# A change to a kernel

A Trainium2 kernel in Tile for eight cores. Each change is traced through the code before it is run; then its result is given, and at the end why.

## The inputs

From the reference program:

~~~python
kernel_name = 'mk_conv_seq_d4_conv_nhwc64_106bd7'
~~~

The reference program's inputs, by name, type and shape, before any split over the cores:

~~~text
x: bfloat16 [4, 64, 64, 64]
L0_conv_Wq: bfloat16 [64, 64]
L0_conv_bq: bfloat16 [64]
L0_conv_Wk: bfloat16 [64, 64]
L0_conv_bk: bfloat16 [64]
L0_conv_Wv: bfloat16 [64, 64]
L0_conv_bv: bfloat16 [64]
L0_conv_gamma: bfloat16 [1]
L1_conv_ln1_g: bfloat16 [64]
L1_conv_ln1_b: bfloat16 [64]
L1_conv_pw1_w: bfloat16 [64, 256]
L1_conv_pw1_b: bfloat16 [256]
L1_conv_dw_w: bfloat16 [3, 3, 1, 256]
L1_conv_dw_b: bfloat16 [256]
L1_conv_sca_w: bfloat16 [128, 128]
L1_conv_sca_b: bfloat16 [128]
L1_conv_pw2_w: bfloat16 [128, 64]
L1_conv_pw2_b: bfloat16 [64]
L1_conv_beta: bfloat16 [1, 1, 1, 64]
L1_conv_ln2_g: bfloat16 [64]
L1_conv_ln2_b: bfloat16 [64]
L1_conv_pw3_w: bfloat16 [64, 256]
L1_conv_pw3_b: bfloat16 [256]
L1_conv_pw4_w: bfloat16 [128, 64]
L1_conv_pw4_b: bfloat16 [64]
L1_conv_gamma: bfloat16 [1, 1, 1, 64]
L3_conv_g_W: bfloat16 [64, 32]
L3_conv_g_b: bfloat16 [32]
L3_conv_phi_W: bfloat16 [64, 32]
L3_conv_phi_b: bfloat16 [32]
L3_conv_theta_W: bfloat16 [64, 32]
L3_conv_theta_b: bfloat16 [32]
L3_conv_w_W: bfloat16 [32, 64]
L3_conv_w_b: bfloat16 [64]
L3_conv_gamma: bfloat16 [64]
L3_conv_beta: bfloat16 [64]
~~~

## The kernel

This version passes the check below. Parts that the changes do not touch are left out, as marked.

~~~python
import numpy as np
import ml_dtypes
import concourse.bass as bass
from concourse import mybir
F32 = mybir.dt.float32
BF = mybir.dt.bfloat16
AF = mybir.ActivationFunctionType
ALU = mybir.AluOpType
# ... lines 9 to 19 stand in the diff
    bf = ml_dtypes.bfloat16
    eye = np.eye(128, dtype=np.float32)
    C = np.eye(64, dtype=np.float32) - 1.0 / 64
    I64 = np.eye(64, dtype=np.float32)
    Z = np.zeros((64, 128), np.float32)
    IC = np.concatenate([I64, C], 1)
    ic = np.zeros((128, 2, 128), np.float32)
    ic[:64, 0] = IC
    ic[64:, 1] = IC
# ... lines 29 to 37 stand in the diff
    mk[7, 64:128, 5] = 0.0
    tap = np.ones((8, 10, 8, 64), np.float32)
# ... lines 40 to 56 left out
def kernel(tc, ins, outs):
    nc = tc.nc
    V, S, P, T = nc.vector, nc.scalar, nc.gpsimd, nc.tensor
# ... lines 60 to 62 left out
    c16_d = nc.inline_tensor(c16, name="c16t")
# ... lines 64 to 67 left out
    with ExitStack() as es:
        cp = es.enter_context(tc.sbuf_pool(name="cp", bufs=1))
        wp = es.enter_context(tc.sbuf_pool(name="wp", bufs=2))
        ep = es.enter_context(tc.sbuf_pool(name="ep", bufs=1))
        pp = es.enter_context(tc.psum_pool(name="pp", bufs=1))
        PID = {nc.sync: nc.sync.partition_id(), S: S.partition_id()}
        ppid = nc.gpsimd.partition_id()
        NE = 8
# ... lines 76 to 82 stand in the diff
            @property
            def t(s):
                return POOLS[s.kind][s.i][:]
            def f(s, *shape):
                a = s.t
                if len(shape) == 1:
                    return a[:, 0:shape[0]]
                n = int(np.prod(shape))
                names = "abcd"[:len(shape)]
                return a[:, 0:n].rearrange("p (%s) -> p %s" % (" ".join(names), " ".join(names)),
                                           **{c: v for c, v in zip(names, shape)})
            def h(s, *shape):
# ... lines 95 to 98 left out
                names = "abcd"[:len(shape)]
                return a[:, 0:n].rearrange("p (%s) -> p %s" % (" ".join(names), " ".join(names)),
                                           **{c: v for c, v in zip(names, shape)})
        class Node:
            pass
        nodes = []
        cur = {"prio": 0}
        def N(eng, cost, fn, deps=(), acq=(), rel=(), prio=None, lat=None, mode="f", at=0.0, cnt=None):
            n = Node()
            n.eng, n.cost, n.fn = eng, cost, fn
# ... lines 109 to 122 stand in the diff
                    w = n.rank + (0.0 if d.eng == n.eng and d.eng in "TS" else d.lat)
                    d.rank = max(getattr(d, "rank", 0.0), w)
            for n in nodes:
                n.prio = -n.rank
            rel_at = []
            eng_t = {}
            succ = {n.idx: [] for n in nodes}
            left = {}
            avail = {}
            for n in nodes:
# ... lines 133 to 142 left out
            order, t, done, pe_mode = [], t0, 0, [None]
            while done < len(nodes):
# ... lines 145 to 148 left out
                for e in cand:
# ... lines 150 to 152 left out
                    for n in cand[e]:
# ... lines 154 to 160 left out
                        key = n.prio
# ... lines 162 to 189 left out
                    order.append(n)
                    done += 1
                    progress = True
                if done == len(nodes):
# ... lines 194 to 196 left out
                assert nxt, "schedule is stuck"
                t = min(nxt)
            return order
# ... lines 200 to 222 stand in the diff
        P.dma_start(out=wqk[:, 1, :], in_=ins["L0_conv_Wk"][:, :])
        S.dma_start(out=idt[:], in_=c16_d[:, 0:128])
        P.dma_start(out=bq[:], in_=ins["L0_conv_bq"][:].unsqueeze(1))
        for hh in range(2):
            P.dma_start(out=wv[64 * hh:64 * hh + 64, :], in_=ins["L0_conv_Wv"][:, :])
        gam0 = ctile("gam0", [128, 1])
# ... lines 229 to 235 stand in the diff
        def ld(name, shape, pieces, eng=None, dt=BF):
            t = K[name] if name in K else ctile(name, shape, dt)
            for o, i in pieces(t):
                if eng is None:
                    N("P", 0.52, lambda o=o, i=i: P.dma_start(out=o, in_=i), prio=3)
                else:
                    eng.dma_start(out=o, in_=i)
            return t
        dww = ins["L1_conv_dw_w"]
        H2 = [slice(0, 64), slice(64, 128)]
# ... lines 246 to 256 left out
        for nm, w in (("mrow", 128), ("taps", 512)):
# ... lines 258 to 264 left out
        ld("scb", [128, 1], lambda t: [(t[:], L1("sca_b")[:].unsqueeze(1))])
# ... lines 266 to 268 left out
        ld("wl3", [128, 3, 32], lambda t: [(t[h, i, :], ins[f"L3_conv_{k}_W"][:, :]) for i, k in enumerate(("theta", "phi", "g")) for h in H2], nc.sync)
        ld("tb", [128, 1], lambda t: [(t[32 * g:32 * g + 32, :], ins["L3_conv_theta_b"][:].unsqueeze(1)) for g in range(4)])
        wwp16 = ctile("wwp16", [34, 64])
        V.memset(wwp16[:], 0.0)
# ... lines 273 to 279 stand in the diff
        xts = [ctile(f"xt{i}", [128, 32, 64]) for i in range(NB)]
        snds = [ctile("snd", [128, 33, 64])] * 2
        XHs = [ctile(f"XH{i}", [128, 9, 66]) for i in range(2)]
        atts = [ctile(f"att{i}", [128, 128]) for i in range(2)]
# ... lines 284 to 289 stand in the diff
        wtp = ctile("wtp", [128, 2, 128])
        wpg = ctile("wpg", [128, 2, 2, 32])
# ... lines 292 to 296 left out
            V.memset(agss[i][:, 128:264].rearrange("p (k f) -> p k f", k=4)[:, :, 32:33], 1.0)
        V.memset(ones[:], 1.0)
# ... lines 299 to 304 stand in the diff
                pt = s1.h(2, 64)
                for i in range(2):
                    T.transpose(pt[0:64, i, :], wqk[:, i, :], idb[0:64, 0:64])
            n = N("T", 0.3, f1, acq=[s1])
            def f2():
                wqkT = ctile("wqkT", [64, 2, 2, 64])
                V.tensor_copy(out=wqkT[:], in_=s1.h(2, 64)[0:64].unsqueeze(2).to_broadcast([64, 2, 2, 64]))
            n = N("V", 0.3, f2, [n], rel=[s1])
# ... lines 313 to 318 left out
            def f4():
                AA = ctile("AA", [128, 128])
                V.tensor_copy(out=AA[:], in_=s2.t[:, 0:128])
                for t in (wv, bv):
                    V.tensor_scalar(out=t[:], in0=t[:], scalar1=K["gam0"][:, 0:1], scalar2=None, op0=ALU.mult)
                bqk = ctile("bqk", [128, 1], F32)
                V.tensor_copy(out=bqk[:], in_=s2.t[:, 128:129])
            return N("V", 0.3, f4, [n], rel=[s2])
        def prep(b, qk, at):
            cur["prio"] = -0.3
            s = Slot("tp")
# ... lines 330 to 336 stand in the diff
                XO[b] = ctile(f"xo{b}", [128, 5, 64])
                V.tensor_copy(out=XO[b][:], in_=s.h(5, 64))
            n = N("V", 0.3, f, [n], rel=[s])
            def f():
                bcast(XT[b][:].rearrange("p (r a) h -> p r (a h)", r=8), XO[b][:, 0:4, :].rearrange("p a h -> p (a h)"))
            cps = [N("P", 0.4, f, [n], lat=2.0)]
            qn = []
            for par in range(2):
                s = Slot("tp")
# ... lines 346 to 370 left out
        def setup():
# ... lines 372 to 429 left out
            def go():
# ... lines 431 to 435 left out
                V.tensor_scalar(out=bm[:], in0=bm[:], scalar1=-1.0 / 64, scalar2=None, op0=ALU.mult)
                bcen = ctile("bcen", [128, 64], F32)
                V.tensor_scalar(out=bcen[:], in0=bf_[:, 0, :], scalar1=bm[:, 0:1], scalar2=None, op0=ALU.add)
                bx2 = ctile("bx2", [128, 64], F32)
                V.tensor_tensor(out=bx2[:], in0=bf_[:, 0, :], in1=bf_[:, 1, :], op=ALU.add)
            out_.append(N("V", 1.0, go, at=AT))
            def go():
                wl3 = g["wl3"]
                for hh in range(2):
# ... lines 445 to 451 stand in the diff
            return out_
        ED, S0, AGR, TH, X4, Y1 = {}, {}, {}, {}, {}, {}
        prev = {"T": None, "S": None}
# ... lines 455 to 461 stand in the diff
                S.activation(eview(), s.t, AF.Exp, **kw())
            m = N("S", cost, f, [n, prev["S"]], rel=[s], prio=0)
            prev["S"] = m
# ... lines 465 to 493 stand in the diff
        AG = [ctile(f"agr{b}", [128, 8, 264]) for b in range(NB)]
        MR = ctile("mr", [64, 8, 34], F32)
        CC = {}
        def open_main():
            CC["es"] = ExitStack()
            outs_ = [t[:] for t in xts + RCV + RM + GR + AG + [MR]]
            CC["cc"] = CC["es"].enter_context(tc.collective(replica_groups=G8, shared_outs=outs_, sems=len(outs_)))
            CC["sems"] = list(CC["cc"].sems)
# ... lines 502 to 508 stand in the diff
            inc = cc.remote_dma_broadcast_einops(dst, src, remote_sem=sem, **(kw or dict(repeat="R p f -> S p R f")))
            cc.wait_inc(sem, inc, acquire=[dst])
        def chain(eng, items, n):
            for c, f in items:
                n = N(eng, c, f, [n])
            return n
        def rsqrt(D, dst, v, n_, tag, n, mask=None):
            def a0():
                D["ri"] = wp.tile([128, n_], mybir.dt.int32, name="ri" + tag, bufs=3)
# ... lines 518 to 522 left out
            items = [(0.075, a0), (0.075, a1)]
# ... lines 524 to 536 left out
        def lnorm(D, s, view, n_, out_name, n, rel, mask=None, bias=None):
# ... lines 538 to 559 left out
        def tr2(D, src, dst, n):
            s = Slot("tp")
            def f():
                pt = s.h(2, 128)
                for p in range(2):
                    T.transpose(pt[:, p, :], D[src][:, 2 * p:2 * p + 2, :].rearrange("p a c -> p (a c)"), idb)
            n = N("T", 0.2, f, [n], acq=[s])
            def g():
                D[dst] = wp.tile([128, 2, 128], BF, name="tro", bufs=3)
                V.tensor_copy(out=D[dst][:], in_=s.h(2, 128))
            return N("V", 0.2, g, [n], rel=[s])
        def mid(b, p, setup_nodes):
            cur["prio"] = -1 + 0.1 * b
            D = {}
            snd = snds[b % 2]
            groups = AVG[b]
            n_vs, first = [None] * 4, [None] * 4
            evs = []
            for gi, g in enumerate(groups):
                gs = slice(g[0], g[-1] + 1)
# ... lines 580 to 586 stand in the diff
                def fr(gs=gs):
                    V.reciprocal(out=D["rs"][:, gs], in_=D["st"][:, gs])
                def fv(gs=gs, ng=ng):
                    V.tensor_tensor(out=D["vs"][:, gs, :], in0=VB[b][:, gs, :], in1=D["rs"][:, gs].unsqueeze(2).to_broadcast([128, ng, 64]), op=ALU.mult)
                n = N("V", 0.09, f, [exp_n[(0, b), 4 * g[-1] + 3], p["v"]])
                nv = chain("V", [(0.09, fr), (0.08 + 0.067 * ng, fv)], n)
                for k in range(4):
                    s = Slot("tp")
                    n = nv if k == 0 else n_last
                    for mt in g:
# ... lines 597 to 603 stand in the diff
                            V.tensor_copy(out=snd[:, 8 * k:8 * k + 8, :], in_=s.f(8, 64))
                            return
                        if gi:
                            V.tensor_tensor(out=snd[:, 8 * k:8 * k + 8, :], in0=s.f(8, 64), in1=snd[:, 8 * k:8 * k + 8, :], op=ALU.add)
# ... lines 608 to 611 left out
                    n = N("V", 0.62, f, [n, first[k]], rel=[s])
                    first[k] = n
            evs = first
            rcv = RCV[b]
            def f():
# ... lines 617 to 623 stand in the diff
                return f
            n = chain("V", [(0.73, tree(4)), (0.4, tree(2)), (0.23, tree(1))], n)
            def f():
                D["x1"] = wp.tile([128, 5, 64], BF, name="x1")
                V.tensor_tensor(out=D["x1"][:].rearrange("p a h -> p (a h)"), in0=rcv[:, 0, :], in1=XO[b][:].rearrange("p a h -> p (a h)"), op=ALU.add)
            n_x1 = n = N("V", 0.23, f, [n])
            s = Slot("tp")
            def f(s=s):
                xc1 = s.f(6, 64)
                for half in range(2):
                    for q in range(3):
                        T.matmul(xc1[H2[half], 2 * q:2 * q + 2, :], D["x1"][:, q + 2 * half, :], cb, start=True, stop=True)
# ... lines 636 to 638 left out
            def f(s=s):
                ptr = s.h(5, 128)
                for j in range(5):
                    T.transpose(ptr[:, j, :], D["xh"][:, j:j + 2, :].rearrange("p a c -> p (a c)"), idb)
            n_tr = n = N("T", 0.3, f, [n], acq=[s])
            XH = XHs[b % 2]
            def f(s=s):
                V.tensor_copy(out=XH[:, 0:4, 1:65], in_=s.h(5, 2, 64)[:, 0:4, 0, :])
            def g(s=s):
                V.tensor_copy(out=XH[:, 4:9, 1:65], in_=s.h(5, 2, 64)[:, 0:5, 1, :])
# ... lines 649 to 655 left out
                def f():
                    T.matmul(so[1].f(8, 64), K["wcL"][0:64, dh, :], XH[0:64, 0:8, dh:dh + 64], start=False, stop=False)
                    T.matmul(so[0].f(8, 64), K["wcL"][64:128, dh, :], XH[64:128, 1:9, dh:dh + 64], start=False, stop=False)
                return f
            def conv(o, w, off, dh):
                def f():
                    T.matmul(so[o].f(8, 64), K[w][:, dh, :], XH[:, off:off + 8, dh:dh + 64], start=False, stop=(dh == 2))
# ... lines 663 to 669 left out
            n1 = n
# ... lines 671 to 673 left out
            def f():
                D["y2s"] = wp.tile([128, 512], BF, name="y2s")
                V.tensor_copy(out=D["y2s"][:], in_=so[1].t)
            n1 = N("V", 0.6, f, [n1], rel=[so[1]])
            def f():
                D["Y"] = wp.tile([128, 512], BF, name="Y")
                D["ysum"] = wp.tile([128, 1], F32, name="ysum")
                V.scalar_tensor_tensor(out=D["Y"][:], in0=so[0].t, scalar=1.0, in1=D["y2s"][:], op0=ALU.mult, op1=ALU.mult, accum_out=D["ysum"][:])
            n = N("V", 0.65, f, [n0, n1], rel=[so[0]])
# ... lines 683 to 689 stand in the diff
                    V.tensor_reduce(out=D["mnb"][:], in_=D["rm"][:].rearrange("p r f -> p (r f)"), axis=AX.X, op=ALU.add)
            n = N("V", 0.1, f, [n])
            sx, sp = Slot("tp"), Slot("tp")
            def f():
                T.matmul(sp.t[:, 0:1], K["scw"][:], D["mnb"][:], start=True, stop=True)
            n = N("T", 0.06, f, [n], acq=[sp, sx])
# ... lines 696 to 705 left out
            def f():
                D["w2s"] = wp.tile([128, 128], BF, name="w2s")
                V.scalar_tensor_tensor(out=D["w2s"][:], in0=K["w2ic"][:], scalar=sp.t[:, 0:1], in1=K["w2b"][:], op0=ALU.mult, op1=ALU.add)
            n = N("V", 0.2, f, [n], rel=[sp])
            def f():
                for w in range(8):
                    T.matmul(sx.f(4, 128)[H2[w // 4], w % 4, :], D["Y"][:, 64 * w:64 * w + 64], D["w2s"][:], start=False, stop=True, skip_group_check=True)
# ... lines 713 to 715 left out
            def f():
                D["x2"] = wp.tile([128, 4, 64], F32, name="x2")
                V.tensor_tensor(out=D["x2"][:], in0=sx.f(4, 128)[:, :, 0:64], in1=K["bx2"][:].unsqueeze(1).to_broadcast([128, 4, 64]), op=ALU.add)
# ... lines 719 to 728 left out
            n1 = N("T", 0.29, pw3(1), [n], acq=[sz[1]])
            n0 = N("T", 0.29, pw3(0), [n1], acq=[sz[0]])
            def f():
                D["z2s"] = wp.tile([128, 512], BF, name="z2s")
                V.tensor_scalar(out=D["z2s"][:], in0=sz[1].t, scalar1=K["b3"][:, 1:2], scalar2=None, op0=ALU.add)
            n1 = N("V", 0.6, f, [n1], rel=[sz[1]])
            def f():
                D["Z"] = wp.tile([128, 512], BF, name="Z")
                V.scalar_tensor_tensor(out=D["Z"][:], in0=sz[0].t, scalar=K["b3"][:, 0:1], in1=D["z2s"][:], op0=ALU.add, op1=ALU.mult)
# ... lines 738 to 746 left out
            def f(s=s):
                D["x3"] = wp.tile([128, 4, 64], BF, name="x3")
                V.tensor_tensor(out=D["x3"][:], in0=s.f(4, 64), in1=D["x2"][:], op=ALU.add)
# ... lines 750 to 759 left out
            n = N("T", 0.25, f, [n], acq=[s])
            def f(s=s):
                D["gs"] = wp.tile([64, 64], F32, name="gs")
                V.tensor_copy(out=D["gs"][:], in_=s.t[0:64, 0:64])
            n = N("V", 0.13, f, [n], rel=[s])
# ... lines 765 to 771 stand in the diff
            def g():
                D["nm"] = wp.tile([64, 1], F32, name="nm")
                V.tensor_reduce(out=D["nm"][:], in_=D["sc"][:], axis=AX.X, op=ALU.max, negate=True)
            n = chain("V", [(0.6, f), (0.13, g)], n)
            def f():
                D["ea"] = wp.tile([64, 64], F32, name="ea")
                D["sa"] = wp.tile([64, 1], F32, name="sa")
                S.activation(D["ea"][:], D["sc"][:], AF.Exp, bias=D["nm"][:, 0:1], accum_out=D["sa"][:])
            n = N("S", 0.35, f, [n], prio=-2)
            def f():
                D["ra"] = wp.tile([64, 1], F32, name="ra")
                V.reciprocal(out=D["ra"][:], in_=D["sa"][:])
            def g():
                D["at"] = wp.tile([64, 2, 64], BF, name="at")
                V.tensor_scalar(out=D["at"][:], in0=D["ea"][:].unsqueeze(1).to_broadcast([64, 2, 64]), scalar1=D["ra"][:, 0:1], scalar2=None, op0=ALU.mult)
            n = chain("V", [(0.075, f), (0.15, g)], n)
            s = Slot("tp")
            def f(s=s):
                T.transpose(s.h(64), D["at"][:].rearrange("p a b -> p (a b)"), idb[0:64, 0:64])
            n = N("T", 0.1, f, [n], acq=[s])
            bd = atts[b % 2]
            def f(s=s):
                for h in H2:
                    V.tensor_copy(out=bd[h, h], in_=s.h(64)[h, :])
            n = N("V", 0.2, f, [n], rel=[s])
            s = Slot("tp")
            def f(s=s):
# ... lines 799 to 805 stand in the diff
            s1, s2 = Slot("tp"), Slot("tp")
            def f():
                xt4 = D["xt4"]
                ppg = s2.t
                for k in range(4):
                    T.matmul(ppg[:, 128 + 32 * k:160 + 32 * k], xt4[:, k % 2, :], wpg[:, k // 2, 1, :], start=True, stop=True, skip_group_check=True)
                for k in range(4):
                    T.matmul(ppg[32 * k:32 * k + 32, 0:128], wpg[:, k // 2, 0, :], xt4[:, k % 2, :], start=True, stop=True, skip_group_check=True)
            n = N("T", 0.5, f, [n], acq=[s2])
            def f():
                for w2 in range(2):
                    T.matmul(s1.t[:, 256 * w2:256 * w2 + 256], wtp[:, w2, :], D["xt4"][:].rearrange("p a b -> p (a b)"), start=True, stop=True, skip_group_check=True)
            n1 = N("T", 0.3, f, [n], acq=[s1])
            def f():
                ags = agss[b % 2]
                ppg = s2.t
                V.tensor_copy(out=ags[:, 0:128], in_=ppg[:, 0:128])
                V.tensor_copy(out=ags[:, 128:264].rearrange("p (k f) -> p k f", k=4)[:, :, 0:32], in_=ppg[:, 128:256].rearrange("p (k f) -> p k f", k=4))
            n = N("V", 0.38, f, [n], rel=[s2])
# ... lines 825 to 836 stand in the diff
            D = {}
            if b in UM:
                sm = Slot("tp")
                for i in range(16):
                    def f(i=i):
# ... lines 842 to 851 stand in the diff
                        V.tensor_copy(out=D["ut"][64 * kk:64 * kk + 34, :], in_=sm.t[64 * kk:64 * kk + 34, :])
# ... lines 853 to 859 stand in the diff
                    def f(i0=i):
                        pn = sn.f(4, 34)
                        for i in range(i0, i0 + UG):
# ... lines 863 to 881 stand in the diff
                for nt in range(4):
                    T.matmul(s.t[0:34, 0:34], D["y1"][:, nt, :], D["y1"][:, nt, :], start=(nt == 0), stop=(nt == 3))
            n = N("T", 0.2, f, [n], acq=[s])
            def f(s=s):
                V.tensor_tensor(out=m2s[0:34, :], in0=s.t[0:34, 0:34], in1=m2s[0:34, :], op=ALU.add)
            n_m = N("V", 0.1, f, [n], rel=[s])
            s = Slot("tp")
            def f(s=s):
                for nt in range(4):
# ... lines 891 to 900 stand in the diff
            wwp, gb = K["wwp16"], K["gb"]
            def f():
# ... lines 903 to 909 stand in the diff
            n = N("V", 0.35, f, [n])
            s = Slot("tp")
            def f(s=s):
                T.matmul(s.t[0:34, 0:64], D["ms"][:], K["wwp"][:], start=True, stop=True)
            n = N("T", 0.3, f, [n], acq=[s])
            def f(s=s):
                D["tt"] = wp.tile([34, 2, 64], F32, name="tt")
                V.tensor_copy(out=D["tt"][:, 0, :], in_=s.t[0:34, 0:64])
                V.tensor_tensor(out=D["tt"][:, 1, :], in0=s.t[0:34, 0:64], in1=K["wwp"][:], op=ALU.mult)
            n = N("V", 0.25, f, [n], rel=[s])
            s = Slot("tp")
            def f(s=s):
                p2_ = s.f(2, 64)[0:34]
                T.matmul(p2_[:, 0, :], K["s34t"][:, 1, :], D["tt"][:, 0, :], start=True, stop=True)
                T.matmul(p2_[:, 1, :], K["s34t"][:, 0, :], D["tt"][:, 1, :], start=True, stop=True)
            n = N("T", 0.4, f, [n], acq=[s])
            def f(s=s):
                p2_ = s.f(2, 64)[0:34]
                st = wp.tile([34, 2, 64], F32, name="stt")
# ... lines 929 to 937 left out
            def f():
                D["sd"] = wp.tile([34, 64], F32, name="sdt")
                S.activation(D["sd"][:], D["vv"][:], AF.Sqrt)
            n = N("S", 1.6, f, [n])
            def f():
                st, sd = D["st"], D["sd"]
# ... lines 944 to 954 left out
            for b in range(NB):
                s = Slot("tp")
                def f(b=b, s=s):
                    pf = s.f(4, 64)
                    for nt in range(4):
                        w = (nt % 2) * 2 + nt // 2
# ... lines 961 to 967 stand in the diff
                    of = RCV[b][:, :, 0:256]
                    bcast(of, D["ob", b][:])
                    for half in range(2):
# ... lines 971 to 1010 stand in the diff
~~~

## The check

Each version is built for the chip and then run in the instruction-level simulator with its race detector on. The run must end, and the outputs must be finite and agree with the reference within bounds. A version can fail by a data race, a semaphore race, a deadlock, NaN or inf, wrong values, a read of memory that it has not written, or a refusal by the build. The simulator fills memory that was never written with NaN and refuses most reads of bytes that still belong to an earlier tile. Tile gives a tile its slot at its first write; tiles of one tag take their slots in the order in which the code first writes them, while other ready work may be reordered; a deadlock over slots is found when the kernel is built.

## Change 1, to the kernel above

~~~diff
--- before.py
+++ after.py
@@ -9,11 +9,11 @@
 AX = mybir.AxisListType
 G8 = [list(range(8))]
 NB = 4
-AVG = [((0, 1), (2, 3))] * 4
+AVG = [((0, 1, 2, 3),)] * 4
 UM = (0, 1, 2)
 UG = 2
 SWP, URG = 2.0, 0.7
-DBG = True
+OKLO, OKHI = 1e-25, 1e25
 def input_shard_spec():
     return {}
 def _consts():
@@ -29,9 +29,11 @@
     cb = np.zeros((128, 128), np.float32)
     cb[:64, :64] = C
     cb[64:, 64:] = C
-    p2 = np.zeros((128, 34), np.float32)
-    p2[0:34, :] = np.eye(34)
-    p2[64:98, :] = np.eye(34)
+    p2 = np.zeros((128, 36), np.float32)
+    p2[0:34, 0:34] = np.eye(34)
+    p2[64:98, 0:34] = np.eye(34)
+    for g in range(4):
+        p2[32 * g:32 * g + 32, 34 + g % 2] = 1.0
     c16 = np.concatenate([eye, ic.reshape(128, 256), cb, p2], 1).astype(bf)
     mk = np.ones((8, 128, 6), np.float32)
     mk[0, 0:64, 0] = 0.0
@@ -76,7 +78,7 @@
         Etiles = [ep.tile([128, 4096], BF, name=f"E{i}") for i in range(NE)]
         EPS = [pp.tile([128, 2, 512], F32, name=f"eps{i}") for i in range(2)]
         TPS = [pp.tile([128, 512], F32, name=f"tp{i}") for i in range(4)]
-        POOLS = {"E": Etiles, "eps": EPS, "tp": TPS}
+        POOLS = {"E": Etiles, "eps": EPS, "tp": TPS, "nm": []}
         class Slot:
             def __init__(s, kind):
                 s.kind, s.i = kind, None
@@ -109,14 +111,15 @@
             n.deps = [d for d in deps if d is not None]
             n.acq, n.rel = list(acq), list(rel)
             n.prio = cur["prio"] if prio is None else prio
-            n.lat = lat if lat is not None else {"V": 0.13, "T": 0.17, "S": 0.17, "P": 0.15, "D": 2.0}[eng]
+            n.lat = lat if lat is not None else {"V": 0.13, "T": 0.2, "S": 0.17, "P": 0.15, "D": 2.0}[eng]
             n.mode, n.at, n.is_exp = mode, at, False
-            n.cnt = cnt if cnt is not None else n.cost * 1950.0
+            n.cnt = cnt if cnt is not None else n.cost * 1365.0
             n.idx = len(nodes)
             nodes.append(n)
             return n
         def list_schedule(t0):
             free = {k: list(range(len(v))) for k, v in POOLS.items()}
+            free["nm"] = [0, 1]
             for n in reversed(nodes):
                 n.rank = getattr(n, "rank", 0.0) + n.cost
                 for d in n.deps:
@@ -200,23 +203,23 @@
         XL, XT, XO, QT, VB = {}, {}, {}, {}, {}
         K = {}
         def load_x(b, engs):
-            t = ctile(f"xl{b}", [64, 10, 64])
+            t = (K[f"xl{b // 2}"] if b % 2 else ctile(f"xl{b // 2}", [128, 10, 64]))[64 * (b % 2):64 * (b % 2) + 64]
             for e, (lo, n, off) in zip(engs, ((1, 8, 0), (0, 1, 63), (9, 1, 8))):
                 pid = PID[e]
                 w0 = pid * 8 if off == 0 else (pid * 8 + off) & 63
                 e.dma_start(out=t[:, lo:lo + n, :], in_=x[b, :, bass.ds(w0, n), :])
             XL[b] = t
         def ctile(name, shape, dt=BF):
-            t = cp.tile(shape, dt, name=name)
-            K[name] = t
-            return t
+            if name not in K:
+                K[name] = cp.tile(shape, dt, name=name)
+            return K[name]
         idt = ctile("idt", [128, 128])
         idb = idt[:]
         wqk = ctile("wqk", [64, 2, 64])
         wv = ctile("wv", [128, 64])
         bq = ctile("bq", [64, 1])
         bv = ctile("bv", [128, 64])
-        cst = ctile("cst", [128, 418])
+        cst = ctile("cst", [128, 420])
         ic, cb = cst[:, 0:256], cst[:, 256:384]
         load_x(0, (nc.sync, S, nc.sync))
         P.dma_start(out=wqk[:, 0, :], in_=ins["L0_conv_Wq"][:, :])
@@ -229,7 +232,7 @@
         P.dma_start(out=gam0[:], in_=_pb(ins["L0_conv_gamma"][:], 128))
         P.dma_start(out=bv[:], in_=_pb(ins["L0_conv_bv"][:], 128))
         load_x(1, (nc.sync,) * 3)
-        nc.sync.dma_start(out=cst[:], in_=c16_d[:, 128:546])
+        nc.sync.dma_start(out=cst[:], in_=c16_d[:, 128:548])
         for b in (2, 3):
             load_x(b, (nc.sync,) * 3)
         pw = {}
@@ -273,7 +276,7 @@
         nc.sync.dma_start(out=wwp16[0:32, :], in_=ins["L3_conv_w_W"][:, :])
         ld("gb", [34, 2, 64], lambda t: [(t[:, 0, :], _pb(ins["L3_conv_gamma"][:], 34)), (t[:, 1, :], _pb(ins["L3_conv_beta"][:], 34))])
         ld("s34t", [34, 2, 34], lambda t: [(t[:], s34_d[:, :, :])], dt=F32)
-        p2f = ctile("p2f", [128, 34], F32)
+        p2f = ctile("p2f", [128, 36], F32)
         wrm = ctile("wrm", [128, 1], F32)
         V.memset(wrm[:], 0.0)
         S.activation(wrm[:], wrm[:], AF.Exp)
@@ -284,6 +287,10 @@
         agss = [ctile(f"ags{i}", [128, 264]) for i in range(2)]
         ones = ctile("ones", [1, 16])
         m2s = ctile("m2s", [64, 34], F32)
+        chk = ctile("chk", [128, 32], F32)
+        ones_f = ctile("ones_f", [128, 1], F32)
+        V.memset(ones_f[:], 1.0)
+        RF = ctile("rf", [128, 8, 1], F32)
         utt = ctile("utt", [128, 512], F32)
         V.memset(utt[:], 0.0)
         w3p = ctile("w3p", [128, 2, 256])
@@ -299,6 +306,7 @@
         for t in (m2s, w3p, wtp, wpg):
             V.memset(t[:], 0.0)
         exp_n = {}
+        SAFE = [False]
         def fold_qk():
             s1, s2 = Slot("tp"), Slot("tp")
             def f1():
@@ -330,7 +338,7 @@
             def f():
                 pt = s.h(5, 64)
                 for j in range(5):
-                    T.transpose(pt[:, j, :], XL[b][:, 2 * j:2 * j + 2, :].rearrange("p a c -> p (a c)"), idb[0:64, 0:64])
+                    T.transpose(pt[:, j, :], XL[b][:, 2 * j:2 * j + 2, :].rearrange("p a c -> p (a c)"), idb[H2[b % 2], H2[b % 2]])
             n = N("T", 0.3, f, acq=[s], at=at)
             def f():
                 XT[b] = xts[b]
@@ -445,7 +453,7 @@
                     hs = H2[hh]
                     V.tensor_copy(out=wtp[hs, hh, :].rearrange("p (g d) -> p g d", g=4), in_=wl3[hs, 0, :].unsqueeze(1).to_broadcast([64, 4, 32]))
                     V.tensor_copy(out=wpg[hs, hh, :, :], in_=wl3[hs, 1:3, :])
-                V.tensor_copy(out=p2f[:], in_=cst[:, 384:418])
+                V.tensor_copy(out=p2f[:], in_=cst[:, 384:420])
                 wwp = ctile("wwp", [34, 64], F32)
                 V.tensor_copy(out=wwp[:], in_=wwp16[:])
             out_.append(N("V", 0.8, go, at=AT))
@@ -455,7 +463,7 @@
         bank = {}
         def exp_chunk(key, i, mm, deps, eslot, eview, kw, cost):
             s = Slot("eps")
-            n = N("T", 0.27, lambda: mm(s.t), [prev["T"]] + deps, acq=[s] + eslot, prio=0, mode=("r", "q")[key[0] // 3], cnt=(512, 256)[key[0] // 3])
+            n = N("T", 0.27, lambda: mm(s.t), [prev["T"]] + deps, acq=[s] + eslot, prio=0, mode="r", cnt=512)
             prev["T"] = n
             n.is_exp = True
             def f():
@@ -465,29 +473,90 @@
             exp_n[key, i] = m
         def l0_exps(b, p):
             ED[b] = [Slot("E") for _ in range(4)]
+            NM = {}
+            def energies(pe, mt, k):
+                for par in range(2):
+                    T.matmul(pe[:, par, :], QT[b][H2[par], mt, :], XT[b][H2[par], 8 * k:8 * k + 8, :], start=True, stop=True)
             for i in range(16):
                 mt, k = i // 4, i % 4
+                deps = ([p["q"][0]] if mt < 2 else [p["q"][1]]) + p["tr"]
+                if SAFE[0] and k == 0:
+                    n = prev["T"]
+                    for q in range(4):
+                        s = Slot("eps")
+                        n = N("T", 0.27, lambda s=s, mt=mt, q=q: energies(s.t, mt, q), [n, prev["S"]] + deps, acq=[s], mode="r")
+                        def f(s=s, mt=mt, q=q):
+                            if mt == 0 and q == 0:
+                                NM["mx"] = wp.tile([128, 4], F32, name="mx0")
+                                NM["nb"] = wp.tile([128, 4], F32, name="nb0")
+                            V.tensor_reduce(out=NM["mx"][:, q:q + 1], in_=s.t.rearrange("p a n -> p (a n)"), axis=AX.X, op=ALU.max)
+                        n = N("V", 1.1, f, [n], rel=[s])
+                    def f(mt=mt):
+                        V.tensor_reduce(out=NM["nb"][:, mt:mt + 1], in_=NM["mx"][:], axis=AX.X, op=ALU.max, negate=True)
+                    nmx = N("V", 0.1, f, [n])
+                if SAFE[0]:
+                    deps = deps + [nmx]
                 def mm(pe, mt=mt, k=k):
                     if mt == 0 and k == 0:
                         S0[b] = wp.tile([128, 4, 4], F32, name="s4")
-                    for par in range(2):
-                        T.matmul(pe[:, par, :], QT[b][H2[par], mt, :], XT[b][H2[par], 8 * k:8 * k + 8, :], start=True, stop=True)
-                deps = ([p["q"][0]] if mt < 2 else [p["q"][1]]) + p["tr"]
+                    energies(pe, mt, k)
                 exp_chunk((0, b), i, mm, deps, [ED[b][mt]] if k == 0 else [],
                           lambda mt=mt, k=k: ED[b][mt].t.rearrange("p (a n) -> p a n", a=2)[:, :, 512 * k:512 * k + 512],
-                          lambda mt=mt, k=k: dict(accum_out=S0[b][:, mt, k:k + 1]), 1.04)
+                          lambda mt=mt, k=k: dict(accum_out=S0[b][:, mt, k:k + 1], **({"bias": NM["nb"][:, mt:mt + 1]} if NM else {})), 1.04)
         EL = {}
+        def l3_max(b, dep, nr):
+            D = {}
+            n = prev["T"]
+            for i in range(16):
+                nt, kp, rh = i // 4, i // 2 % 2, i % 2
+                s = Slot("eps")
+                def f(s=s, nt=nt, kp=kp, rh=rh):
+                    for kk in range(2):
+                        T.matmul(s.t[:, kk, :], TH[b][kp][H2[kk], 128 * nt:128 * nt + 128], AGR[b][H2[kk], 4 * rh:4 * rh + 4, 0:128], start=True, stop=True)
+                n = N("T", 0.27, f, [n, prev["S"]] + dep, acq=[s], mode="r")
+                def f(s=s, i=i, nt=nt):
+                    if i == 0:
+                        D["mx"] = wp.tile([128, 4, 4], F32, name="mx3")
+                    V.tensor_reduce(out=D["mx"][:, nt, i % 4:i % 4 + 1], in_=s.t.rearrange("p a n -> p (a n)"), axis=AX.X, op=ALU.max)
+                n = N("V", 1.1, f, [n], rel=[s])
+            def f():
+                D["nb"] = wp.tile([128, 4], BF, name="nb3")
+                with nc.allow_low_precision("the row maximum rounded to bf16"):
+                    V.tensor_reduce(out=D["nb"][:], in_=D["mx"][:], axis=AX.X, op=ALU.max, negate=True)
+            n = N("V", 0.1, f, [n])
+            s = Slot("tp")
+            def f():
+                for kk in range(2):
+                    for nt in range(4):
+                        T.transpose(s.h(4, 128)[64 * kk:64 * kk + 1, nt, :], D["nb"][:, nt:nt + 1], idb)
+            n = N("T", 0.5, f, [n], acq=[s], mode="c")
+            def f():
+                row = nmrow(nr)
+                for kk in range(2):
+                    V.memset(row[64 * kk:64 * kk + 1, 512:640], 1.0)
+                    V.tensor_copy(out=row[64 * kk:64 * kk + 1, 0:512], in_=s.h(512)[64 * kk:64 * kk + 1, :])
+            return [N("V", 1.5, f, [n], acq=[nr], rel=[s])]
+        def nmrow(nr):
+            return K[f"xl{nr.i}"][:].rearrange("p a c -> p (a c)")
         def l3_exps(b, dep):
             EL[b] = [Slot("E") for _ in range(4)]
+            nr = Slot("nm")
+            if SAFE[0]:
+                dep = dep + l3_max(b, dep, nr)
+            safe = SAFE[0]
             for i in range(16):
                 r, kp = i // 2, i % 2
                 def mm(pe, r=r, kp=kp):
                     for kk in range(2):
-                        ks = slice(32 * (2 * kp + kk), 32 * (2 * kp + kk) + 32)
-                        T.matmul(pe[:, kk, :], AGR[b][ks, r, 0:128], TH[b][ks, :], start=True, stop=True)
+                        T.matmul(pe[:, kk, :], AGR[b][H2[kk], r, 0:128], TH[b][kp][H2[kk], :], start=True, stop=not safe)
+                        if safe:
+                            row = nmrow(nr)[64 * kk:64 * kk + 1, :]
+                            T.matmul(pe[:, kk, :], row[:, 512:640], row[:, 0:512], start=False, stop=True)
                 exp_chunk((3, b), i, mm, dep, [EL[b][i // 4]] if i % 4 == 0 else [],
                           lambda i=i: EL[b][i // 4].t.rearrange("p (q n) -> p q n", q=4)[:, i % 4, :].rearrange("p (a n) -> p a n", a=2),
                           lambda: {}, 0.91)
+            if safe:
+                prev["S"].rel.append(nr)
         RCV = [ctile(f"rcv{b}", [128, 8, 320]) for b in range(NB)]
         RM = [ctile(f"rm{b}", [128, 8, 1], F32) for b in range(NB)]
         GR = [ctile(f"gr{b}", [64, 8, 64], F32) for b in range(NB)]
@@ -502,7 +571,7 @@
         def open_final():
             CC["es"].close()
             CC["es"] = ExitStack()
-            CC["cc"] = CC["es"].enter_context(tc.collective(replica_groups=G8, shared_outs=[t[:, :, 0:256] for t in RCV], sems=NB))
+            CC["cc"] = CC["es"].enter_context(tc.collective(replica_groups=G8, shared_outs=[t[:, :, 0:256] for t in RCV] + [RF[:]], sems=NB + 1))
             CC["sems"] = list(CC["cc"].sems)
         def bcast(dst, src, **kw):
             cc, sem = CC["cc"], CC["sems"].pop(0)
@@ -580,7 +649,7 @@
                 ng = len(g)
                 def f(gi=gi, gs=gs):
                     if gi == 0:
-                        D["st"] = wp.tile([128, 4], F32, name="st")
+                        D["st"] = chk[:, 4 * b:4 * b + 4]
                         D["rs"] = wp.tile([128, 4], F32, name="rs")
                         D["vs"] = wp.tile([128, 4, 64], BF, name="vs")
                     V.tensor_reduce(out=D["st"][:, gs], in_=S0[b][:, gs, :], axis=AX.X, op=ALU.add)
@@ -597,7 +666,7 @@
                         def f(k=k, s=s, mt=mt, g=g):
                             for par in range(2):
                                 T.matmul(s.t[H2[par], :], D["vs"][:, mt, :], ED[b][mt].t[:, 2048 * par + 512 * k:2048 * par + 512 * k + 512], start=(mt == g[0]), stop=(mt == g[-1]))
-                        n = N("T", 0.265, f, [n], acq=[s] if mt == g[0] else [], rel=[ED[b][mt]] if k == 3 else [], mode="c", cnt=1024)
+                        n = N("T", 0.265, f, [n], acq=[s] if mt == g[0] else [], rel=[ED[b][mt]] if k == 3 else [], mode="c", cnt=512)
                     n_last = n
                     def f(k=k, s=s, gi=gi):
                         if gi == 0 and len(groups) > 1:
@@ -617,7 +686,7 @@
                 bs = snd[:]
                 ov = bass.AP(bs.tensor, bs.offset, [list(bs.ap[0]), [256, 8], [1, 320]])
                 bcast(rcv[:], ov, rearrange="R p S f -> S p R f")
-            n = N("P", 0.3, f, evs, lat=2.0)
+            n = N("P", 0.3, f, evs, lat=2.35)
             def tree(w):
                 def f():
                     V.tensor_tensor(out=rcv[:, 0:w, :], in0=rcv[:, 0:w, :], in1=rcv[:, w:2 * w, :], op=ALU.add)
@@ -683,7 +752,7 @@
             def f():
                 D["rm"] = RM[b]
                 bcast(RM[b][:], D["ysum"][:])
-            n = N("P", 0.3, f, [n], lat=1.0)
+            n = N("P", 0.3, f, [n], lat=1.3)
             def f():
                 D["mnb"] = wp.tile([128, 1], BF, name="mnb")
                 with nc.allow_low_precision("eight fp32 partial sums to one bf16 matmul operand"):
@@ -765,7 +834,7 @@
             def f():
                 D["gr"] = GR[b]
                 bcast(GR[b][:], D["gs"][:])
-            n = N("P", 0.3, f, [n], lat=1.3)
+            n = N("P", 0.3, f, [n], lat=1.7)
             def f():
                 D["sc"] = wp.tile([64, 64], F32, name="sc")
                 V.tensor_reduce(out=D["sc"][:], in_=D["gr"][:].rearrange("p r f -> p f r"), axis=AX.X, op=ALU.add)
@@ -799,7 +868,7 @@
                 T.matmul(s.f(256), bd[:], D["x3"][:].rearrange("p a b -> p (a b)"), start=True, stop=True)
             n = N("T", 0.17, f, [n], acq=[s])
             def f(s=s):
-                X4[b] = D["x4"] = cp.tile([128, 4, 64], BF, name=f"x4_{b}")
+                X4[b] = D["x4"] = ctile(f"x4_{b}", [128, 4, 64])
                 V.tensor_tensor(out=D["x4"][:], in0=s.f(4, 64), in1=D["x3"][:], op=ALU.add)
             n_x4 = n = N("V", 0.33, f, [n], rel=[s])
             n = tr2(D, "x4", "xt4", n)
@@ -825,12 +894,16 @@
             def f():
                 AGR[b] = AG[b]
                 bcast(AG[b][:], agss[b % 2][:])
-            n = N("P", 0.3, f, [n], lat=1.8)
-            def f():
-                TH[b] = wp.tile([128, 512], BF, name="th")
-                V.tensor_scalar(out=TH[b][:], in0=s1.t, scalar1=K["tb"][:, 0:1], scalar2=None, op0=ALU.add)
-            n1 = N("V", 0.6, f, [n1], rel=[s1])
-            return [n, n1], n_x4
+            n = N("P", 0.3, f, [n], lat=2.25)
+            nth = []
+            TH[b] = {}
+            for v in range(2):
+                def f(v=v):
+                    TH[b][v] = wp.tile([128, 512], BF, name=f"th{v}")
+                    V.tensor_scalar(out=TH[b][v][:], in0=s1.t, scalar1=K["tb"][:, 0:1], scalar2=cst[:, 418 + v:419 + v], op0=ALU.add, op1=ALU.mult)
+                nth.append(N("V", 0.66, f, [n1], rel=[s1] if v else []))
+                n1 = nth[-1]
+            return [n] + nth, n_x4
         def u3(b):
             cur["prio"] = 6 + 0.1 * b
             sn = Slot("tp")
@@ -842,10 +915,10 @@
                         r, kp = i // 2, i % 2
                         ev = EL[b][i // 4].t.rearrange("p (q n) -> p q n", q=4)[:, i % 4, :].rearrange("p (a n) -> p a n", a=2)
                         for kk in range(2):
-                            k = 2 * kp + kk
+                            k = kp + 2 * kk
                             T.matmul(sm.t[64 * kk:64 * kk + 34, :], AGR[b][:, r, 128 + 34 * k:162 + 34 * k], ev[:, kk, :], start=(i == 0), stop=(i == 15))
                     n = N("T", 0.27, f, [exp_n[(3, b), i]] + ([n] if i else []), acq=[sm] if i == 0 else [],
-                          rel=[EL[b][i // 4]] if i % 4 == 3 else [], mode="c", cnt=1024)
+                          rel=[EL[b][i // 4]] if i % 4 == 3 else [], mode="c", cnt=512)
                 def f():
                     D["ut"] = utt
                     for kk in range(2):
@@ -853,7 +926,7 @@
                 n = N("V", 1.2, f, [n], rel=[sm])
                 def f():
                     for nt in range(4):
-                        T.matmul(sn.f(4, 34)[:, nt, :], D["ut"][:, 128 * nt:128 * nt + 128], K["p2f"][:], start=True, stop=True, skip_group_check=True)
+                        T.matmul(sn.f(4, 34)[:, nt, :], D["ut"][:, 128 * nt:128 * nt + 128], K["p2f"][:, 0:34], start=True, stop=True, skip_group_check=True)
                 n = N("T", 1.0, f, [n], acq=[sn])
             else:
                 for i in range(0, 16, UG):
@@ -863,19 +936,19 @@
                             r, kp = i // 2, i % 2
                             ev = EL[b][i // 4].t.rearrange("p (q n) -> p q n", q=4)[:, i % 4, :].rearrange("p (a n) -> p a n", a=2)
                             for kk in range(2):
-                                k = 2 * kp + kk
+                                k = kp + 2 * kk
                                 for nt in range(4):
                                     T.matmul(pn[:, nt, :], ev[:, kk, 128 * nt:128 * nt + 128], AGR[b][:, r, 128 + 34 * k:162 + 34 * k],
                                              start=(i == 0 and kk == 0 and nt == 0), stop=(i == 15 and kk == 1), skip_group_check=True)
                     n = N("T", 0.28 * UG, f, [exp_n[(3, b), i + UG - 1]] + ([n] if i else []), acq=[sn] if i == 0 else [],
                           rel=[EL[b][i // 4]] if (i + UG) % 4 == 0 else [])
             def f():
-                D["rs"] = wp.tile([128, 4], F32, name="rsu")
-                V.reciprocal(out=D["rs"][:], in_=sn.f(4, 34)[:, :, 32])
+                D["rs"] = chk[:, 16 + 4 * b:20 + 4 * b]
+                V.reciprocal(out=D["rs"], in_=sn.f(4, 34)[:, :, 32])
             def g():
                 D["y1"] = wp.tile([128, 4, 34], BF, name="y1")
-                V.tensor_tensor(out=D["y1"][:], in0=sn.f(4, 34), in1=D["rs"][:].unsqueeze(2).to_broadcast([128, 4, 34]), op=ALU.mult)
-            n = N("V", 0.08, f, [n])
+                V.tensor_tensor(out=D["y1"][:], in0=sn.f(4, 34), in1=D["rs"].unsqueeze(2).to_broadcast([128, 4, 34]), op=ALU.mult)
+            n_r = n = N("V", 0.08, f, [n])
             n_y = n = N("V", 0.23, g, [n], rel=[sn])
             s = Slot("tp")
             def f(s=s):
@@ -891,10 +964,34 @@
                     T.transpose(s.h(4, 128)[0:34, nt, :], D["y1"][:, nt, :], idb)
             n = N("T", 0.35, f, [n_y], acq=[s], prio=cur["prio"] + 0.05)
             def f(s=s):
-                Y1[b] = cp.tile([34, 4, 128], BF, name=f"yt{b}")
+                Y1[b] = ctile(f"yt{b}", [34, 4, 128])
                 V.tensor_copy(out=Y1[b][:], in_=s.h(4, 128)[0:34])
             n = N("V", 0.4, f, [n], rel=[s], prio=cur["prio"] + 0.05)
-            return n_m, n
+            return n_m, n, n_r
+        FLAG = {}
+        def flag(rec_nodes, after):
+            cur["prio"] = 7
+            D = {}
+            def f():
+                D["ge"] = wp.tile([128, 32], F32, name="ckg", bufs=1)
+                V.tensor_scalar(out=D["ge"][:], in0=chk[:], scalar1=OKLO, scalar2=None, op0=ALU.is_ge)
+            def g():
+                D["le"] = wp.tile([128, 32], F32, name="ckl", bufs=1)
+                D["n"] = wp.tile([128, 1], F32, name="ckn", bufs=1)
+                V.scalar_tensor_tensor(out=D["le"][:], in0=chk[:], scalar=OKHI, in1=D["ge"][:], op0=ALU.is_le, op1=ALU.mult, accum_out=D["n"][:])
+            n = N("V", 0.08, f, rec_nodes)
+            n = N("V", 0.1, g, [n])
+            n = N("P", 0.3, lambda: bcast(RF[:], D["n"][:]), [n, after], lat=1.3)
+            def f():
+                D["t"] = wp.tile([128, 1], F32, name="ckt", bufs=1)
+                V.tensor_reduce(out=D["t"][:], in_=RF[:].rearrange("p r f -> p (r f)"), axis=AX.X, op=ALU.add)
+            n = N("V", 0.1, f, [n])
+            s = Slot("tp")
+            n = N("T", 0.1, lambda: T.matmul(s.t[0:1, 0:1], D["t"][:], ones_f[:], start=True, stop=True), [n], acq=[s])
+            def f():
+                FLAG["n"] = ctile("flag", [1, 1], mybir.dt.int32)
+                V.tensor_copy(out=FLAG["n"][:], in_=s.t[0:1, 0:1])
+            N("V", 0.1, f, [n], rel=[s])
         def final(ms_nodes, yt_nodes, x4_nodes):
             cur["prio"] = 8
             D = {}
@@ -903,7 +1000,7 @@
                 D["mr"] = MR
                 bcast(MR[:], m2s[:])
                 open_final()
-            n = N("P", 0.3, f, ms_nodes, lat=1.0)
+            n_b = n = N("P", 0.3, f, ms_nodes, lat=1.0)
             def f():
                 D["ms"] = wp.tile([34, 34], F32, name="ms")
                 V.tensor_reduce(out=D["ms"][:], in_=D["mr"][0:34].rearrange("p r f -> p f r"), axis=AX.X, op=ALU.add)
@@ -961,7 +1058,7 @@
                         T.matmul(pf[:, w, :], Y1[b][:, nt, :], D["wsc"][:], start=True, stop=True, skip_group_check=True)
                 n = N("T", 0.25, f, [n0, yt_nodes[b]], acq=[s])
                 def f(b=b, s=s):
-                    D["ob", b] = cp.tile([128, 256], BF, name=f"ob{b}")
+                    D["ob", b] = ctile(f"ob{b}", [128, 256])
                     V.tensor_tensor(out=D["ob", b][:].rearrange("p (a c) -> p a c", a=4), in0=s.f(4, 64), in1=X4[b][:], op=ALU.add)
                 n = N("V", 0.35, f, [n, x4_nodes[b]], rel=[s])
                 def f(b=b):
@@ -971,40 +1068,41 @@
                         dst = out[b].rearrange("h (r f w) c -> f h r (w c)", r=8, f=2)
                         (nc.sync if half == 0 else nc.scalar).dma_start(out=dst[half], in_=RCV[b][64 * half:64 * half + 64, :, 0:256])
                 n = N("P", 0.3, f, [n], lat=1.6)
+            return n_b
+        def network(pr, su):
+            mids, x4n, un = {}, {}, {}
+            for b in range(NB):
+                l0_exps(b, pr[b])
+            if su is None:
+                su = setup()
+            for b in range(NB):
+                mids[b], x4n[b] = mid(b, pr[b], su)
+            for b in range(NB):
+                l3_exps(b, mids[b])
+                un[b] = u3(b)
+            n = final(*([un[b][i] for b in range(NB)] for i in range(2)), [x4n[b] for b in range(NB)])
+            return [un[b][2] for b in range(NB)], n
+        ENG = {mybir.EngineType.PE, mybir.EngineType.Activation, mybir.EngineType.DVE, mybir.EngineType.Pool}
         cur["prio"] = 0.3
         qk = fold_qk()
-        after = []
-        pr = {}
-        mids = {}
-        x4n = {}
-        su = None
-        for b in range(NB):
-            pr[b] = prep(b, qk, (0.0, 8.0, 11.0, 12.0)[b])
-        for b in range(NB):
-            l0_exps(b, pr[b])
-        su = setup()
-        for b in range(NB):
-            mids[b], x4n[b] = mid(b, pr[b], su)
-        un = {}
-        for b in range(NB):
-            l3_exps(b, mids[b])
-            un[b] = u3(b)
-        final([un[b][0] for b in range(NB)], [un[b][1] for b in range(NB)], [x4n[b] for b in range(NB)])
-        order = list_schedule(3.8)
-        if DBG:
-            for key, n in exp_n.items():
-                if key[1] in (0, 15):
-                    print("EXP", key, round(n.t0, 2))
-            print("END", round(max(n.t0 + n.cost for n in order), 2))
-            for n in order:
-                if n.prio == -1.0:
-                    print("M0", n.eng, n.fn.__code__.co_firstlineno, round(n.rdy, 2), round(n.t0, 2), round(n.t0 - n.rdy, 2))
-            bz = {}
-            for n in order:
-                bz[n.eng] = bz.get(n.eng, 0) + n.cost
-            print(bz)
-        with tc.manual_schedule(engines={mybir.EngineType.PE, mybir.EngineType.Activation, mybir.EngineType.DVE, mybir.EngineType.Pool}):
+        pr = {b: prep(b, qk, (0.0, 8.0, 11.0, 12.0)[b]) for b in range(NB)}
+        flag(*network(pr, None))
+        with tc.manual_schedule(engines=ENG):
             open_main()
-            for n in order:
+            for n in list_schedule(3.8):
                 n.fn()
             CC["es"].close()
+        ok = nc.values_load(FLAG["n"][:], min_val=0, max_val=32768)
+        nodes.clear()
+        exp_n.clear()
+        prev.update(T=None, S=None)
+        SAFE[0] = True
+        with tc.If(ok < 32768):
+            network({b: {"q": [None, None], "v": None, "tr": []} for b in range(NB)}, [])
+            order = list_schedule(0.0)
+            with tc.manual_schedule(engines=ENG):
+                V.memset(m2s[:], 0.0)
+                open_main()
+                for n in order:
+                    n.fn()
+                CC["es"].close()
~~~

### Trace

1. Hunks in order.
- `AVG` becomes one group of four; `OKLO, OKHI` replace `DBG`.
- `p2` grows to 36 columns with two alternating 32-partition masks.
- Scheduler: pool `nm` with two tokens; `lat` and `cnt` constants move.
- `xl` tiles: two batches in one `[128, 10, 64]`; `ctile` now caches by name; `cst` is 420 wide, `p2f` 36.
- New tiles: `chk`, `ones_f`, `RF`. Transposes take an identity block at `H2[b % 2]`.
- L3 energies: contraction 64 with masked `th0`/`th1`; `u3` uses `k = kp + 2 * kk`.
- L0 and L3 get safe forms with row maxima in `mx0`, `nb0`, `mx3`, `nb3` and the row in `xl`.
- The final collective gains `RF` and one semaphore. `st`, `rsu` move into `chk`.
- `flag`, `network`, `values_load` and a second network under `tc.If`.

2. Constants. Columns: 128 + 256 + 128 + 36 = 548, and `c16_d[:, 128:548]` is 420 wide. Inside `cst`, p2 starts at 256 + 128 = 384, so mask v is column 384 + 34 + v = 418 + v. This matches `cst[:, 418 + v:419 + v]`. `p2f` copies 384:420, 36 columns, and its matmul reads `[:, 0:34]`, the old width.

3. Is the two-scalar `tensor_scalar` legal? `K["tb"]` comes from `ld` with default `dt=BF`, and `cst` is also BF. The Trainium skill's page on DVE scalar operands says that two pointer scalars must share a dtype; they do. Output is BF in SBUF and the only tensor input from PSUM is `s1.t`. Legal.

4. `load_x`. b=0 creates `xl0` and takes partitions 0:64; b=1 finds `K["xl0"]` and takes 64:128; b=2 and 3 do so with `xl1`. `ctile` is defined after `load_x` but before its first call. For b=1, `XL[1]` and `idb[64:128, 64:128]` start at the same partition, and that diagonal block is an identity. Out is 128 by 64. Correct.

5. L3 mapping. Theta is repeated in four 32-row groups by `wtp`. With kp=0, kk=0: contraction rows 0:64, mask keeps group 0, k=0. kp=1, kk=0: group 1, k=1. kp=0, kk=1: rows 64:128, group 2, k=2. kp=1, kk=1: group 3, k=3. So k = kp + 2kk, the formula in both `u3` branches. Each output `pe[:, kk, :]` is its own 2 KiB bank, so the two row tiles do not share a bank.

6. `AVG`. Group g=(0,1,2,3): start at mt=0, stop at mt=3 in one bank, quadrants by `H2[par]`. `len(groups) > 1` is false and `if gi` is false, so the copy is in the left-out lines 608 to 611. That path cannot be inspected. ED slots are released at k=3 of each mt, as listed.

7. `chk` coverage. L0 writes columns 4b:4b+4, b=0..3, giving 0:16. `u3` writes 16+4b:20+4b, giving 16:32. All 32 are written before `flag`, because its first node waits on the four `n_r`; those follow the L3 exps, AGR and mid in every batch, thus the L0 sums too. `D["rs"]` is now an AP and the multiply in `u3` uses `D["rs"].unsqueeze(2)` accordingly.

8. Flag count. `ge` is 0/1, `le` is 0/1 times `ge`, summed over 32 columns; eight cores by 128 partitions gives 32 * 8 * 128 = 32768, exact in fp32. The matmul contracts 128 fp32 values with `ones_f`, which is memset. The cast lands in an int32 `[1, 1]`. `If(ok < 32768)` therefore runs only when some sum is out of range, and all cores sum the same `RF`, so they branch alike.

9. Does the `RF` broadcast use the right collective? It depends on `after`, the node whose function ends with `open_final()`. The new collective has NB+1 = 5 semaphores; four `RCV` broadcasts and one `RF` pop them. Main collective: 16 + 4 + 4 + 4 + 4 + 1 is no concern, since `outs_` is unchanged. Two broadcasts of one collective never pop the same semaphore.

10. `th` slots in the first network. Tags `th0` and `th1` have two slots, so TH[2] needs the readers of TH[0] done. Those are 32 matmuls in 16 nodes, whose eps slots are released by ScalarE, not by VectorE. By costs, L0 exps take 16.6 per batch; mid(2) begins one batch before L0 ends and is a chain of roughly 38, so TH[2] falls around 21 after L0's end, while exps(0) end near 15. TH[3] near 38 is after exps(1) near 29. No ring appears.

11. Same question in the safe network. There L3 readers of TH include `l3_max`, whose eps slots are freed by V reductions. If V's order put TH[2] ahead of those reductions, V would wait on T and T on V. Each L0 batch costs about 17.6 of reductions plus 16.6 of exps, near 34. mid(2) has 34 before L0 ends, with V about half taken, against a chain near 38, so it should not finish there. The `l3_max(0)` reductions have far larger rank. mid(2) then finishes during or after exps(0). During exps(0), its reads need no V, but mid(3) matmuls placed before the last of them may need V work behind TH[2]. That would be a ring found at build. The estimate is too close to decide; the scheduler's selection lines are left out. A possible fault, not a proven one.

12. Safe arithmetic. L0: max over par and q on output partitions m, negated into `nb0[:, mt]`, used as the per-partition `bias`. L3: `nb3` holds -max per n; transposes put it at partitions 0 and 64; `row[:, 512:640]` ones times `row[:, 0:512]` adds -max to each column n. `start=True, stop=False`, then `start=False, stop=True` in one bank: one accumulation group. Row width 10 * 64 = 640. The tile was last read by prep, so reuse is ordered.

13. `nm` tokens: acquired by the copy in `l3_max`, released by the last exp through `prev["S"].rel.append(nr)`, done before scheduling. Two tokens and a serial chain: never exhausted. `None` deps are filtered by `if d is not None`.

14. Restart. `nodes`, `exp_n`, `prev` are cleared; `XT`, `QT`, `VB`, `XO` persist. `m2s` is memset again. `ctile` caching avoids a second allocation of `x4_`, `yt`, `ob`. `xl` shrinks by 2560 bytes against 2048 more for `th`, so growth is small. `values_load` stands after `CC["es"].close()`.

15. Weighing. The first network's changes close with numbers. The riskiest new access is the L3 energy over 64 rows, closed by `scalar2=cst[:, 418 + v:419 + v]` with `k = kp + 2 * kk`. The remaining doubt is slot order of `th0`/`th1` in the branch, which is built even when not taken. The forecast is a pass, with a build deadlock as the main alternative.

Verdict before the run: it passes the check (chance of passing: 62 in 100).

### Result

The version deadlocked.

~~~text
concourse.bass_interp.DeadlockException: Deadlock detected!
Tile th0_3225 (needed by I-3226, InstTensorScalarPtr from kernel.py::903) is waiting for a slot of tag 'th0' (without tag= or offset=, a tile's tag is its name) of pool 'wp' (bufs=2); all of that tag's slots are held by th0_2590, th0_2910.
If the tiles on a line above must be live at the same time, raise bufs= for their tag or give some of them another tag.
Core 0, ins I-3229, InstTensorReduce from kernel.py::520 deadlocked waiting for instruction I-3226, InstTensorScalarPtr from kernel.py::903 to start in instruction I-3229
Core 0, ins I-3231, InstTensorScalarPtr from kernel.py::903 deadlocked waiting for instruction I-3229, InstTensorReduce from kernel.py::520 to start in instruction I-3231
Core 0, ins I-3231, InstTensorScalarPtr from kernel.py::903 deadlocked waiting for instruction I-3226, InstTensorScalarPtr from kernel.py::903 to start in instruction I-3231
Core 0, ins I-3234, InstTensorReduce from kernel.py::520 deadlocked waiting for instruction I-3231, InstTensorScalarPtr from kernel.py::903 to start in instruction I-3234
Core 0, ins I-3235, InstTensorTensor from kernel.py::692 deadlocked waiting for instruction I-3234, InstTensorReduce from kernel.py::520 to start in instruction I-3235
Core 0, ins I-3236, InstMatmult from kernel.py::515 deadlocked waiting for instruction I-3229, InstTensorReduce from kernel.py::520 to complete in instruction I-3236
Core 0, ins I-3237, InstMatmult from kernel.py::515 deadlocked waiting for instruction I-3229, InstTensorReduce from kernel.py::520 to complete in instruction I-3237
Core 0, ins I-3237, InstMatmult from kernel.py::515 deadlocked waiting for instruction I-3236, InstMatmult from kernel.py::515 to start in instruction I-3237
Core 0, ins I-3238, InstTensorReduce from kernel.py::520 deadlocked waiting for instruction I-3236, InstMatmult from kernel.py::515 to complete in instruction I-3238
Core 0, ins I-3238, InstTensorReduce from kernels/tile_own_fd0
~~~

## Trying a fix

Step 11 found this ring and left it undecided. I-3226 (line 903) needs a third `th0` slot while th0_2590 and th0_2910 hold both. The `l3_max` reduction I-3229 (line 520) is queued behind it and frees the `eps` slot for I-3236 (line 515). A repair can give one slot per batch.

~~~diff
--- before.py
+++ after.py
@@ -499,5 +499,5 @@
                 def mm(pe, mt=mt, k=k):
                     if mt == 0 and k == 0:
-                        S0[b] = wp.tile([128, 4, 4], F32, name="s4")
+                        S0[b] = wp.tile([128, 4, 4], F32, name="s4", bufs=NB)
                     energies(pe, mt, k)
                 exp_chunk((0, b), i, mm, deps, [ED[b][mt]] if k == 0 else [],
@@ -900,5 +900,5 @@
             for v in range(2):
                 def f(v=v):
-                    TH[b][v] = wp.tile([128, 512], BF, name=f"th{v}")
+                    TH[b][v] = wp.tile([128, 512], BF, name=f"th{v}", bufs=NB)
                     V.tensor_scalar(out=TH[b][v][:], in0=s1.t, scalar1=K["tb"][:, 0:1], scalar2=cst[:, 418 + v:419 + v], op0=ALU.add, op1=ALU.mult)
                 nth.append(N("V", 0.66, f, [n1], rel=[s1] if v else []))
~~~

With four slots for each of `th0` and `th1`, no batch waits for an earlier batch's matmuls, so VectorE passes I-3226 and reaches the reductions. `s4` gets the same cover, since its first write could also wait on VectorE work behind reductions. The cost is 4096 plus 128 bytes per partition, which likely fits although some tiles are left out. The cut message may hide a second ring or a race inside the branch, so a pass is likely but not assured. Chance of passing: 66 in 100.

The patched version was refused by the build.

~~~text
ValueError: Not enough space for pool "ep" with 64 kb per partition, max_allocated=0 in MemoryType.SB. There was 59.875 kb per partition left
Pool allocated at kernel.py:73
~~~

### A second try, on top of the first

The first cause was not refuted. The patch fell short on space, and the build stopped before any slot order was tested. Pool `ep` needs 64 kb and found 59.875 kb, so 4.125 kb is missing. Two more slots for `th0` and `th1` take 4 * 1024 bytes, and two more for `s4` take 128: 4224 bytes, exactly 4.125 kb. The bytes added are thus the whole shortfall, and SBUF had none spare. The repair can give each safe batch its own theta pair without new bytes. In the branch `xts[b]`, 4096 bytes per partition, is last read at printed lines by the L0 energies, and `mid` starts after exp 15 of that batch. The pair needs 2048 bytes there. The first network must keep its `wp` tiles, because the branch reads `XT` again. `s4` returns to two slots; its reader starts `mid`.

~~~diff
--- before.py
+++ after.py
@@ -499,5 +499,5 @@
                 def mm(pe, mt=mt, k=k):
                     if mt == 0 and k == 0:
-                        S0[b] = wp.tile([128, 4, 4], F32, name="s4", bufs=NB)
+                        S0[b] = wp.tile([128, 4, 4], F32, name="s4")
                     energies(pe, mt, k)
                 exp_chunk((0, b), i, mm, deps, [ED[b][mt]] if k == 0 else [],
@@ -900,5 +900,8 @@
             for v in range(2):
                 def f(v=v):
-                    TH[b][v] = wp.tile([128, 512], BF, name=f"th{v}", bufs=NB)
+                    if SAFE[0]:
+                        TH[b][v] = xts[b][:].rearrange("p a c -> p (a c)")[:, 512 * v:512 * v + 512]
+                    else:
+                        TH[b][v] = wp.tile([128, 512], BF, name=f"th{v}")
                     V.tensor_scalar(out=TH[b][v][:], in0=s1.t, scalar1=K["tb"][:, 0:1], scalar2=cst[:, 418 + v:419 + v], op0=ALU.add, op1=ALU.mult)
                 nth.append(N("V", 0.66, f, [n1], rel=[s1] if v else []))
~~~

Space returns to the size that fitted before. In the branch the theta writes wait only for that batch's own L0 energies, already finished when `mid` begins, so VectorE no longer waits on matmuls behind its own reductions. New risks are a left-out late reader of `xts`, and the local write to a buffer that the collective shares, though `RCV` is written locally too. Another ring, for instance over `s4`, may still be hidden by the cut message. Chance of passing: 66 in 100.

The patched version passed the check.

The run confirms that the kernel, branch included, builds and fits, and that it passes the check in the simulator; the patched version was not run on a chip. The ring was found at build, so its absence is shown even if the branch is not entered. The output does not print whether `ok < 32768` held, so the run does not show that the safe path's values are right. The patch removes the wait for a `th` slot in the branch. The forecast's "wait only for that batch's own L0 energies" is too narrow: `in0=s1.t` also waits for the theta matmuls. The first forecast's "likely fits" guessed at left-out tiles. A dependency on the `nth` node could be another place to mend.

## Why change 1 failed

`list_schedule` hands out `E`, `eps`, `tp` and `nm`, but not the two slots of `th0` and `th1`, and no dependency keeps batch b's theta write behind the readers of batch b-2. Before the change the same gap did no harm: the L3 energies that read theta had their `eps` slots freed by ScalarE exps, so no VectorE reduction that frees one stood behind the write.

On a chip. The build stops while the instructions are being ordered, so no program exists and nothing reaches a chip.

The trace in hindsight. Step 11 described this ring and then put it aside: "mid(2) has 34 before L0 ends", "The `l3_max(0)` reductions have far larger rank". From them it concluded "mid(2) then finishes during or after exps(0)", which the message contradicts: the third live theta tile is written with `l3_max` reductions still queued behind it. It took sums of costs and ranks for an order. A lower-ranked node can be placed whenever a higher-ranked one is not ready, and the reductions must wait for their matmuls.

The printed code offered a firmer test. The `nth` node has only `[n1]` and no `acq` for a `th` slot, while `l3_max` reads `TH[b]` and frees `eps` through VectorE. Step 15 should have ranked the missing dependency above its estimate.

The buffer to reuse stood in `l0_exps`: at printed lines the branch reads `XT` there before `mid` of the same batch.

Step 9 also miscounts. `xts + RCV + RM + GR + AG + [MR]` is 5 * 4 + 1 = 21 buffers, not the sum written there; its conclusion about the final five semaphores is unaffected.

To carry over. When a hand-made scheduler fixes engine order and a tag has fewer slots than batches, look for a dependency from the last reader of the old tile to the write that reuses its slot, or for an emitted order that is known to keep them apart without a ring. Do this again when a change makes those readers wait on the writing engine, as `l3_max` did; estimated times replace neither. Before adding slots, check the space, and look for a buffer whose last reader already precedes the write.
